# A change to a kernel

A Trainium2 kernel in raw Bass. Each change is traced through the code before it is run; then its result is given, and at the end why.

## The inputs

The reference program's inputs, by name, type and shape:

~~~text
x: float32 [2, 256, 128]
ctx_1024: float32 [2, 512, 128]
mask_BxS2_bf1: bool [2, 512]
mask_BxS2_bk0: bool [2, 512]
L0_attn_Wq: float32 [128, 128]
L0_attn_Aq: float32 [128, 8]
L0_attn_Bq: float32 [8, 128]
L0_attn_Wk: float32 [128, 128]
L0_attn_Ak: float32 [128, 8]
L0_attn_Bk: float32 [8, 128]
L0_attn_Wv: float32 [128, 128]
L0_attn_Av: float32 [128, 8]
L0_attn_Bv: float32 [8, 128]
L0_attn_Wp: float32 [128, 128]
L0_xattn_ln1_s: float32 [128]
L0_xattn_ln1_b: float32 [128]
L0_xattn_lnc_s: float32 [128]
L0_xattn_lnc_b: float32 [128]
L0_xattn_Wq: float32 [128, 1024]
L0_xattn_Wkv: float32 [128, 2048]
L0_xattn_null_kv: float32 [2, 64]
L0_xattn_Wo: float32 [1024, 128]
L0_xattn_lno_s: float32 [128]
L0_xattn_lno_b: float32 [128]
L0_ffn_gate_w: float32 [8, 128]
L0_ffn_balance_bias: float32 [8]
L0_ffn_w1: float32 [8, 256, 128]
L0_ffn_w2: float32 [8, 128, 256]
L1_attn_Wq: float32 [128, 128]
L1_attn_bq: float32 [128]
L1_attn_Wk: float32 [128, 128]
L1_attn_bk: float32 [128]
L1_attn_Wv: float32 [128, 128]
L1_attn_bv: float32 [128]
L1_attn_Wo: float32 [128, 128]
L1_attn_bo: float32 [128]
L1_xattn_Wq: float32 [128, 128]
L1_xattn_bq: float32 [128]
L1_xattn_Wk: float32 [128, 128]
L1_xattn_bk: float32 [128]
L1_xattn_Wv: float32 [128, 128]
L1_xattn_bv: float32 [128]
L1_xattn_Wo: float32 [128, 128]
L1_xattn_bo: float32 [128]
L1_ffn_gate_w: float32 [64, 128]
L1_ffn_gate_b: float32 [64]
L1_ffn_w1: float32 [64, 88, 128]
L1_ffn_w2: float32 [64, 128, 88]
L1_ffn_w3: float32 [64, 88, 128]
L1_ffn_ws1: float32 [176, 128]
L1_ffn_ws2: float32 [128, 176]
L1_ffn_ws3: float32 [176, 128]
~~~

## The kernel

This version passes the check below. Parts that the changes do not touch are left out, as marked.

~~~python
from contextlib import ExitStack
import numpy as np
import concourse.bass as bass
from concourse import mybir
P = 128
B, T, S2 = 2, 256, 512
N = B * T
NT = N // P
H = 16
DH = P // H
XC = 8
XD = 64
E0, F0, K0 = 8, 256, 2
E1, F1, K1, CAP = 64, 88, 6, 64
W = 64
PAD = T + W
EPS_POST, EPS_X = 1e-5, 1e-6
BIG = 1e30
BLK = 384
F32, F16, BF16, U8 = mybir.dt.float32, mybir.dt.float16, mybir.dt.bfloat16, mybir.dt.uint8
ALU = mybir.AluOpType
ACT = mybir.ActivationFunctionType
AX = mybir.AxisListType.X
ds = bass.ds
COLS = ["ln1_s", "ln1_b", "lnc_s", "lnc_b", "a1_bq", "a1_bk", "a1_bv", "x1_bq", "x1_bk", "x1_bv"]
ROWS = ["lno_s", "lno_b", "a1_bo", "x1_bo"]
C_ID, C_HM, C_SL, C_REL, C_WIN, C_NH, C_HALF, C_LT = 0, 128, 144, 160, 544, 1056, 1184, 1186
C_ALL = C_LT + E0 * E0
G_CUM, G_ONE, G_SLOT = 0, 128, 640
G_ALL = 640 + E1 * CAP
def shape_constants():
    p = np.arange(P)
    c = np.zeros((P, C_ALL), np.float32)
    c[:, C_ID:C_ID + P] = np.eye(P)
    c[:, C_HM:C_HM + H] = p[:, None] // DH == np.arange(H)
    start = 2.0 ** -0.5
    c[:, C_SL:C_SL + H] = -np.float32(start * start ** np.arange(H))
    j = np.arange(P)
    near = np.where(j[None] <= p[:, None], p[:, None] - j[None], -1e34)
    c[:, C_REL:C_REL + BLK] = np.concatenate([near, p[:, None] - j[None] + P, near], 1)
    win = np.zeros((P, 4, P), np.float32)
    win[:W, 0::2, :W] = 1e9
    c[:, C_WIN:C_WIN + 512] = win.reshape(P, 512)
    heads = np.zeros((P, XC, H), np.float32)
    for k in range(XC):
        heads[:XD, k, 2 * k] = 1
        heads[XD:, k, 2 * k + 1] = 1
    c[:, C_NH:C_NH + P] = heads.reshape(P, P)
    c[:, C_HALF:C_HALF + 2] = p[:, None] // XD == np.arange(2)
    c[:, C_LT:C_ALL] = (np.arange(E0)[None] < np.arange(E0)[:, None]).reshape(1, E0 * E0)
    g = np.zeros((P, G_ALL), np.float16)
    g[:, G_CUM:G_CUM + P] = p[:, None] <= j[None]
    g[:, G_ONE:G_ONE + 512] = 1
    g[:, G_SLOT:G_SLOT + E1 * CAP] = np.arange(E1 * CAP)[None] // E1 + 1
    return c, g
def decoder(nc, x, ctx, mask_x0, mask_x1, consts, halfs, cols, rows, gate_rows, lora, w_a0, w_x0, wo_x0, null_kv,
            gate0, w_e0, w_a1, w_x1, gate1, w13_e1, w2_e1, ws13, ws2, out):
    with ExitStack() as stack:
        def sb(name, shape, dt=F32):
            return stack.enter_context(nc.sbuf_tensor(name, shape, dt))
        def sem(name):
            return stack.enter_context(nc.semaphore(name))
        ps = stack.enter_context(nc.psum_tensor("ps", [P, 8, 512], F32))
        PT_BANK, O_BANK, Y_BANK = 4, 6, 7
        cs = sb("cs", [P, C_ALL])
        hs = sb("hs", [P, G_ALL], F16)
        vec = sb("vec", [P, len(COLS)])
        row = sb("row", [P, len(ROWS), P])
        grow = sb("grow", [P, E0 + E1])
        ident = cs[:, C_ID:C_ID + P]
        lora_sb = sb("lora_sb", [8, 6, P])
        wa0 = sb("wa0", [P, 4, P])
        wa1 = sb("wa1", [P, 4, P])
        wx1 = sb("wx1", [P, 4, P])
        x0ring = sb("x0ring", [P, 2, 3, P])
        nkv = sb("nkv", [P, 2])
        wo_all = sb("wo_all", [P, XC, P])
        g0w = sb("g0w", [P, E0])
        g1w = sb("g1w", [P, E1])
        e0w = sb("e0w", [P, E0, 2, F0])
        ws13_sb = sb("ws13_sb", [P, 4, F1])
        ws2_sb = sb("ws2_sb", [F1, 2, P])
        RING = 4
# ... lines 84 to 87 left out
        X = sb("X", [P, NT, P])
        XB = sb("XB", [P, NT, P])
        R = sb("R", [P, NT, P])
        XT = sb("XT", [P, N])
        XN = sb("XN", [P, NT, P])
        XTP = sb("XTP", [P, B, PAD])
        C = sb("C", [P, 8, P])
        CN = sb("CN", [P, 8, P])
        CNT = sb("CNT", [P, B * S2])
        CT = sb("CT", [P, N])
        QT = sb("QT", [P, N])
        KT = sb("KT", [P, B * PAD])
        V = sb("V", [P, 8, P])
        OT = sb("OT", [P, N])
        Kh = sb("Kh", [P, 2, B * PAD])
        VM = P + 16
        Vh = sb("Vh", [P, 2, 8, VM])
        region = sb("region", [P, 8192])
        def part_of(buffer, first, **sizes):
            names = " ".join(sizes)
            width = int(np.prod(list(sizes.values())))
            return buffer[:, first:first + width].rearrange(f"p ({names}) -> p {names}", **sizes)
        NS = part_of(region, 0, i=2, c=1024)
        PR = part_of(region, 2048, i=2, c=1024)
        PTS = part_of(region, 4096, i=2, c=1024)
        NM = sb("NM", [P, 2, 4])
        MN = sb("MN", [P, 2, 4])
        RS = sb("RS", [P, 2, 4])
        RI = sb("RI", [P, 2, 4])
# ... lines 117 to 126 left out
        region2 = sb("region2", [P, 5120])
        QC = part_of(region2, 0, i=2, c=N)
        KC = part_of(region2, 1024, i=2, c=B * S2)
        VC = part_of(region2, 3072, i=2, t=8, c=P)
        OC = sb("OC", [P, 2, N])
        nk2 = sb("nk2", [P, 2])
        nv16 = sb("nv16", [P, XC, H])
        nvo = sb("nvo", [H, P])
        SN = sb("SN", [P, 2, NT, 2])
        DN = sb("DN", [P, 2, 2])
        PN = sb("PN", [P, 2, 2])
        TS = sb("TS", [P, 2, 2])
        PNN = sb("PNN", [P, NT, H])
        PNT = sb("PNT", [H, N])
# ... lines 141 to 153 left out
        MC = sb("MC", [P, B])
        MVB = sb("MVB", [P, B])
# ... lines 156 to 159 left out
        MX = sb("MX", [P, NT])
        NMX = sb("NMX", [P, NT])
        SX = sb("SX", [P, NT])
        EX = part_of(CNf, 0, t=NT, e=E1)
        SC = part_of(CNf, 256, t=NT, e=E1)
        SB = part_of(CNf, 512, t=NT, e=E1)
        T8 = sb("T8", [P, NT, 8])
        GTM = part_of(CNf, 768, t=NT, e=E1)
        EQM = part_of(npf, 0, t=NT, e=E1)
        LEAD = E1 // 2
        SCAN = sb("SCAN", [P, 2, NT, LEAD + E1])
        ROOM = sb("ROOM", [P, NT])
        SEL = part_of(npf, 256, t=NT, e=E1)
        SELh = sb("SELh", [P, NT, E1], F16)
        WT = part_of(npf, 512, t=NT, e=E1)
        XH = sb("XH", [P, NT, P], F16)
        XL = sb("XL", [P, NT, P], F16)
        QS = sb("QS", [P, NT, E1], F16)
        PH = region[:].bitcast(F16).rearrange("p (t s e) -> p t s e", t=NT, s=CAP)
        XBT = part_of(region2, 0, e=E1, s=CAP)
        e0f = e0w[:].rearrange("p e k f -> p (e k f)")
        ZG = part_of(e0f[0:F1, :], 0, k=2, n=N)
        ZH = part_of(e0f[0:F1, :], 1024, k=2, n=N)
        PM = part_of(e0f, 2048, i=2, n=N)
        GG = sb("GG", [F1, 2, 2 * CAP])
        HG = sb("HG", [F1, 2, 2 * CAP])
        PW = sb("PW", [P, 2, NT, 2 * CAP])
        YS = sb("YS", [P, 2, P])
# ... lines 188 to 197 left out
            wo_all = sem("load_wo_all")
# ... lines 199 to 202 left out
        const_ready = sem("const_ready")
# ... lines 204 to 239 left out
        class x0:
# ... lines 241 to 244 left out
            q = sem("x0_q")
            k = sem("x0_k")
            v = sem("x0_v")
            sn = sem("x0_sn")
            oc = sem("x0_oc")
            scores = sem("x0_scores")
            neg = sem("x0_neg")
# ... lines 252 to 280 left out
        SEL_DONE = 19
        LAST = 3
        def run_steps(eng, steps, step, before=4, unroll=2):
            for t in range(before):
                step(t, t % 2)
            with eng.Fori(before // unroll, steps // unroll) as i:
                for k in range(unroll):
                    step(unroll * i + k, k % 2)
            for t in range(steps, steps + LAST):
                step(t, t % 2)
        def run_pairs(eng, pair):
            for t in range(RING):
                pair(t, t)
            with eng.Fori(1, PAIRS // RING) as i:
                for r in range(RING):
                    pair(RING * i + r, r)
            for t in range(PAIRS, PAIRS + 2):
                pair(t, t % RING)
        def known(t):
            return isinstance(t, int)
# ... lines 301 to 339 left out
        PAIRS = E1 // 2
# ... lines 341 to 394 left out
            def root(n):
                pool.wait_ge(const_ready, 1)
                pool.wait_ge(ln_var, n + 1)
                nc.gpsimd.tensor_tensor(rstd[:], ve[:], mhalf[:], ALU.pow).then_inc(ln_rstd, 1)
# ... lines 399 to 463 left out
        def _(pe):
            def turn(n, k, bank=Y_BANK):
                for t in range(NT):
                    last = nc.tensor.transpose(ps[:, bank, t * P:(t + 1) * P], k[:, t, :], ident)
                last.then_inc(turned, 1)
# ... lines 469 to 530 left out
            def out_proj(s, w):
                pe.wait_ge(s.act_out, 3)
                for t in range(NT):
                    last = nc.tensor.matmul(ps[:, Y_BANK, t * P:(t + 1) * P], OT[:, t * P:(t + 1) * P], w[:, 3, :],
                                            start=True, stop=True)
                last.then_inc(s.proj, 1)
# ... lines 537 to 554 left out
            pe.wait_ge(ld.halfs, 16)
            pe.wait_ge(const_ready, 1)
            head_steps(a0)
            out_proj(a0, wa0)
# ... lines 559 to 566 left out
                    last.then_inc(turned, 1)
            pe.wait_ge(x0.null_w, 1)
            pe.wait_ge(ld.wo_all, 16)
            for c in range(XC):
                last = nc.tensor.matmul(ps[0:H, 3, 0:P], nv16[:, c, :], wo_all[:, c, :],
                                        start=(c == 0), stop=(c == XC - 1))
            last.then_inc(x0.nvo_ps, 1)
            def project_q(c, p):
                pe.wait_ge(x0.w_odd if p else x0.w_even, 16 * (c // 2 + 1) if known(c) else (c - p) * 8 + 16)
                nc.tensor.matmul(ps[:, 0, :], x0ring[:, p, 0, :], XT[:], start=True, stop=True).then_inc(x0.q_ps, 1)
            def project_k(c, p):
                for b in range(B):
                    last = nc.tensor.matmul(ps[:, 2 + b, :], x0ring[:, p, 1, :], CNT[:, b * S2:(b + 1) * S2],
                                            start=True, stop=True)
                last.then_inc(x0.k_ps, 1)
            def project_v(c, p):
                for t in range(8):
                    last = nc.tensor.matmul(ps[:, t // 4, (t % 4) * P:(t % 4 + 1) * P], CNT[:, t * P:(t + 1) * P],
                                            x0ring[:, p, 2, :], start=True, stop=True)
                last.then_inc(x0.v_ps, 1)
            def null_scores(c, p):
                pe.wait_ge(x0.q, c + 1)
                for t in range(NT):
                    last = nc.tensor.matmul(ps[:, 2, 2 * t:2 * t + 2], QC[:, p, t * P:(t + 1) * P], nk2[:],
                                            start=True, stop=True)
                last.then_inc(x0.sn_ps, 1)
            def out_chunk(c, p):
                for t in range(NT):
                    nc.tensor.matmul(ps[:, Y_BANK, t * P:(t + 1) * P], OC[:, p, t * P:(t + 1) * P],
                                            wo_all[:, ds(c, 1), :].rearrange("p a d -> p (a d)"),
                                            start=False, stop=False, skip_group_check=True)
            def unit(c, cp, j, last_chunk=False):
                u, p = 4 * c + j, j % 2
                if not known(u) or u < 4 * XC:
                    if j == 0:
                        pe.wait_ge(x0.v, c + 1)
                    elif j == 1:
                        pe.wait_ge(x0.sn, c + 1)
                    elif last_chunk:
                        pe.wait_ge(x0.neg, u - 1)
                    else:
                        pe.wait_ge(x0.k if j == 3 else x0.q, c + 2)
                    b, r = j // 2, XD * p
                    for k in range(2):
                        last = nc.tensor.matmul(ps[:, 2 * p + k, :], QC[r:r + XD, cp, b * T + k * P:b * T + (k + 1) * P],
                                                KC[r:r + XD, cp, b * S2:(b + 1) * S2], start=True, stop=True)
                    last.then_inc(x0.scores, 1)
                if not known(u) or 2 <= u < 4 * XC + 2:
                    pe.wait_ge(x0.probs, u - 1)
                    if not known(u) or u >= 3:
                        pe.wait_ge(x0.flip_act, u - 2)
                        pe.wait_ge(x0.flip_dve, u - 2)
                    for kt in range(4):
                        for k in range(2):
                            last = nc.tensor.transpose(
                                ps[:, PT_BANK + kt // 2, (kt % 2) * T + k * P:(kt % 2) * T + (k + 1) * P],
                                PR[:, p, k * S2 + kt * P:k * S2 + (kt + 1) * P], ident)
                    last.then_inc(x0.flipped, 1)
                if not known(u) or u >= 3:
                    vp, w = (cp, 0) if j == 3 else (1 - cp, j + 1)
                    pe.wait_ge(x0.flip_act, u - 2)
                    pe.wait_ge(x0.flip_dve, u - 2)
                    if j == 3 and (not known(c) or c >= 1):
                        pe.wait_ge(x0.oc, c)
                        out_chunk(c - 1, 1 - cp)
                    b, r = w // 2, XD * (w % 2)
                    if j < 3 or not known(c) or c < XC:
                        for kt in range(4):
                            last = nc.tensor.matmul(ps[r:r + XD, O_BANK, b * T:(b + 1) * T],
                                                    VC[:, vp, 4 * b + kt, r:r + XD],
                                                    PTS[:, 1 - p, kt * T:(kt + 1) * T],
                                                    start=(kt == 0), stop=(kt == 3))
                        last.then_inc(x0.heads, 1)
                if not known(u) or u < 4 * XC:
                    if j == 1 and not last_chunk:
                        pe.wait_ge(x0.neg, 4 * c + 1)
                        project_q(c + 1, 1 - cp)
                        pe.wait_ge(x0.neg, 4 * c + 2)
                        project_k(c + 1, 1 - cp)
                    if j == 3 and not last_chunk:
                        pe.wait_ge(x0.neg, 4 * c + 3)
                        project_v(c + 1, 1 - cp)
                        pe.wait_ge(x0.neg, 4 * c + 4)
                        null_scores(c + 1, 1 - cp)
# ... lines 651 to 668 left out
                unit(XC - 2 + j // 4, j // 4, j % 4, last_chunk=j >= 4)
            for j in range(3):
                unit(XC, 0, j)
            pe.wait_ge(x0.oc, XC)
            out_chunk(XC - 1, 1)
            pe.wait_ge(x0.probs, 4 * XC)
            for t in range(NT):
                last = nc.tensor.transpose(ps[0:H, 0, t * P:(t + 1) * P], PNN[:, t, :], ident)
            last.then_inc(x0.pnt_ps, 1)
            pe.wait_ge(x0.pnt, 1)
            pe.wait_ge(x0.nvo, 1)
            for t in range(NT):
# ... lines 681 to 692 left out
            def hidden(e):
                for k in range(2):
                    if e >= 2:
                        pe.wait_ge(e0.silu, 2 * (e - 2) + k + 1)
                    nc.tensor.matmul(ps[:, 2 * (e % 2) + k, :], e0w[:, e, 0, k * P:(k + 1) * P], XT[:],
                                     start=True, stop=True).then_inc(e0.hidden, 1)
# ... lines 699 to 823 left out
        def _(act):
# ... lines 825 to 849 left out
            def heads_out(s, bias):
                act.wait_ge(s.heads, H)
                nc.scalar.activation(OT[:], ps[:, O_BANK, :], ACT.Identity, bias=bias).then_inc(s.act_out, 1)
# ... lines 853 to 858 left out
            head_steps(a0)
            act.wait_ge(const_ready, 1)
            heads_out(a0, zcol[:])
            act.wait_ge(ld.vectors, 48)
# ... lines 863 to 866 left out
            act.wait_ge(turned, 4)
            nc.scalar.copy(CT[:], ps[:, 2, :]).then_inc(turned_out, 1)
            act.wait_ge(x0.nvo_ps, 1)
            nc.scalar.copy(nvo[:], ps[0:H, 3, 0:P]).then_inc(x0.nvo, 1)
            act.wait_ge(turned, 5)
            nc.scalar.activation(XT[:], ps[:, Y_BANK, :], ACT.Identity, bias=vec[:, 1:2],
                                 scale=vec[:, 0:1]).then_inc(turned_out, 1)
            def q_out(c, p):
                act.wait_ge(x0.q_ps, c + 1)
                nc.scalar.mul(QC[:, p, :], ps[:, 0, :], -H ** -0.5).then_inc(x0.q, 1)
            def k_out(c, p):
                act.wait_ge(x0.k_ps, c + 1)
                nc.scalar.copy(KC[:, p, :].rearrange("p (b k) -> p b k", b=B), ps[:, 2:4, :]).then_inc(x0.k, 1)
            def v_out(c, p):
                act.wait_ge(x0.v_ps, c + 1)
                nc.scalar.copy(VC[:, p, :, :].rearrange("p (b t) d -> p b (t d)", b=2), ps[:, 0:2, :]).then_inc(x0.v, 1)
            def unit(c, cp, j, last_chunk=False):
                u, p = 4 * c + j, j % 2
                if not known(u) or u < 4 * XC:
                    act.wait_ge(x0.peak, u + 1)
                    if not known(u) or u >= 2:
                        act.wait_ge(x0.flipped, u - 1)
                    for k in range(2):
                        nc.scalar.activation(PR[:, p, k * S2:(k + 1) * S2], NS[:, p, k * S2:(k + 1) * S2], ACT.Exp,
                                             bias=NM[:, p, k:k + 1], scale=-1.0, accum_out=RS[:, p, k:k + 1])
                    nc.scalar.activation(PN[:, p, :], DN[:, p, :], ACT.Exp).then_inc(x0.exps, 1)
                if not known(u) or 2 <= u < 4 * XC + 2:
                    act.wait_ge(x0.flipped, u - 1)
                    if not known(u) or u >= 4:
                        act.wait_ge(x0.heads, u - 3)
                    nc.scalar.copy(PTS[:, p, 0:512], ps[:, PT_BANK, :]).then_inc(x0.flip_act, 1)
                if (not known(u) or u < 4 * XC) and not last_chunk:
                    if j == 1:
                        q_out(c + 1, 1 - cp)
                        k_out(c + 1, 1 - cp)
                    if j == 3:
                        v_out(c + 1, 1 - cp)
                if j == 2 and (not known(c) or c >= 1):
                    act.wait_ge(x0.heads, 4 * c)
                    nc.scalar.copy(OC[:, 1 - cp, :], ps[:, O_BANK, :]).then_inc(x0.oc, 1)
            q_out(0, 0)
            k_out(0, 0)
            v_out(0, 0)
# ... lines 910 to 913 left out
                    unit(2 * i + j // 4, j // 4, j % 4)
            for j in range(8):
                unit(XC - 2 + j // 4, j // 4, j % 4, last_chunk=j >= 4)
            for j in range(3):
                unit(XC, 0, j)
            act.wait_ge(x0.pnt_ps, 1)
            nc.scalar.copy(PNT[:], ps[0:H, 0, :]).then_inc(x0.pnt, 1)
            act.wait_ge(turned, 6)
            nc.scalar.copy(XT[:], ps[:, 0, :]).then_inc(turned_out, 1)
            act.wait_ge(e0.route, 1)
            nc.scalar.activation(EZ0[:], Z0[:], ACT.Exp, scale=-1.0).then_inc(e0.ez, 1)
# ... lines 925 to 930 left out
            act.wait_ge(turned, 7)
            nc.scalar.copy(XTP[:, :, W:], ps[:, Y_BANK, :].rearrange("p (b t) -> p b t", b=B)).then_inc(turned_out, 1)
            act.wait_ge(a1.proj, 1)
            act.wait_ge(x1m.bq, 1)
            nc.scalar.activation(QT[:], ps[:, 0, :], ACT.Identity, bias=scaled_bq[:, 0:1],
                                 scale=DH ** -0.5).then_inc(a1.act_out, 1)
            act.wait_ge(a1.proj, 3)
            nc.scalar.copy(V[:].rearrange("p (b t) d -> p b (t d)", b=2), ps[:, 2:4, :]).then_inc(a1.act_out, 1)
            head_steps(a1)
            heads_out(a1, vec[:, 6:7])
            act.wait_ge(x1.proj, 2)
            nc.scalar.copy(V[:, 0:NT, :], ps[:, 2, :].rearrange("p (t d) -> p t d", t=NT)).then_inc(x1.act_out, 1)
            act.wait_ge(x1m.mean_ps, 1)
            nc.scalar.copy(MC[:], ps[:, 3, 0:B]).then_inc(x1m.mean, 1)
# ... lines 945 to 985 left out
        def _(dve):
            def norm(n, src, dst, eps):
                if n:
                    dve.wait_ge(ln_done, n)
                for t in range(NT):
                    last = nc.vector.bn_stats(st[:, t, :], src[:, t, :])
                last.then_inc(ln_chain, 1)
                dve.wait_ge(ln_chain, 2 * n + 1)
                for t in range(NT):
                    last = nc.vector.bn_aggr(mv[:, t, :], st[:, t, :])
                last.then_inc(ln_chain, 1)
                dve.wait_ge(ln_chain, 2 * n + 2)
                nc.vector.tensor_scalar(ve[:], mv[:, :, 1], eps, None, ALU.add).then_inc(ln_var, 1)
                dve.wait_ge(ln_rstd, n + 1)
                for t in range(NT):
                    last = nc.vector.tensor_scalar(dst[:, t, :], src[:, t, :], mv[:, t, 0:1], rstd[:, t:t + 1],
                                                   ALU.subtract, ALU.mult)
                last.then_inc(ln_done, 1)
            def head_steps(s, slopes=False):
                window = s.kind == "window"
                n_neg = 3 if s.kind == "padded" else 2
                def step(t, p):
# ... lines 1008 to 1033 left out
                    if not known(t) or 1 <= t < H + 1:
# ... lines 1035 to 1043 left out
                        for a, w, k in parts:
                            last = nc.vector.tensor_scalar(PR[:, q, a:a + w], PR[:, q, a:a + w], RI[:, q, k:k + 1],
                                                           None, ALU.mult)
                        last.then_inc(s.probs, 1)
                    if (not known(t) or 2 <= t < H + 2) and not window:
                        dve.wait_ge(s.flipped, t - 1)
                        if not known(t) or t >= 4:
                            dve.wait_ge(s.heads, t - 3)
                        nc.vector.tensor_copy(PTS[:, p, BLK:2 * BLK], ps[:, PT_BANK + 1, 0:BLK]).then_inc(s.flip_dve, 1)
                run_steps(dve, H, step)
            dve.wait_ge(weff_ps, 1)
            dve.wait_ge(ld.w_a0, 16)
            nc.vector.scalar_tensor_tensor(wa0[:, 0:3, :], ps[:, 0, 0:3 * P].rearrange("p (k d) -> p k d", k=3), 2.0,
                                           wa0[:, 0:3, :], ALU.mult, ALU.add).then_inc(weff, 1)
            dve.wait_ge(a0.proj, 2)
            nc.vector.tensor_copy(KT[:, 0:N], ps[:, 2, :]).then_inc(a0.k_out, 1)
            dve.wait_ge(ld.ctx, 16)
            norm(0, C[:, 0:4], CN[:, 0:4], EPS_X)
            norm(1, C[:, 4:8], CN[:, 4:8], EPS_X)
            dve.wait_ge(ld.nkv, 16)
            nc.vector.tensor_scalar(nk2[:], cs[:, C_HALF:C_HALF + 2], nkv[:, 0:1], None, ALU.mult)
            nc.vector.tensor_scalar(nv16[:].rearrange("p c h -> p (c h)"), cs[:, C_NH:C_NH + P], nkv[:, 1:2], None,
                                    ALU.mult).then_inc(x0.null_w, 1)
            dve.wait_ge(ld.mask, 32)
            nc.vector.tensor_scalar(negpad[:], maskb[:, 0], -BIG, BIG, ALU.mult, ALU.add).then_inc(x0.negpad, 1)
            head_steps(a0, slopes=True)
            dve.wait_ge(a0.proj, 4)
            nc.vector.tensor_tensor(R[:], ps[:, Y_BANK, :].rearrange("p (t d) -> p t d", t=NT), X[:],
                                    ALU.add).then_inc(a0.resid, 1)
            dve.wait_ge(a0.resid, 1)
            norm(2, R, X, EPS_POST)
            dve.wait_ge(ln_done, 3)
            norm(3, X, XN, EPS_X)
            dve.wait_ge(x0.negpad, 1)
            def null_out(c, p):
                dve.wait_ge(x0.sn_ps, c + 1)
                nc.vector.tensor_copy(SN[:, p], ps[:, 2, 0:2 * NT].rearrange("p (t h) -> p t h", t=NT)
                                      ).then_inc(x0.sn, 1)
            def unit(c, cp, j, last_chunk=False):
                u, p = 4 * c + j, j % 2
                b = j // 2
                if not known(u) or u < 4 * XC:
                    if j == 0:
                        dve.wait_ge(x0.sn, c + 1)
                    dve.wait_ge(x0.scores, u + 1)
                    ns = NS[:, p, :].rearrange("p (k s) -> p k s", k=2)
                    null = SN[:, cp, 2 * b:2 * b + 2, p]
                    nc.vector.tensor_copy(NM[:, p, 0:2], null)
                    for k in range(2):
                        last = nc.vector.tensor_tensor_reduce(out=ns[:, k, :], in0=ps[:, 2 * p + k, :],
                                                              in1=negpad[:, b, :], scale=1.0, scalar=3e38,
                                                              op0=ALU.add, op1=ALU.min, accum_out=MN[:, p, k:k + 1])
                    last.then_inc(x0.neg, 1)
                    dve.wait_ge(x0.neg, u + 1)
                    nc.vector.tensor_tensor(NM[:, p, 0:2], MN[:, p, 0:2], NM[:, p, 0:2], ALU.min).then_inc(x0.low, 1)
                    dve.wait_ge(x0.low, u + 1)
                    nc.vector.tensor_tensor(DN[:, p, :], NM[:, p, 0:2], null, ALU.subtract).then_inc(x0.peak, 1)
                    if j == 3 and not last_chunk:
                        null_out(c + 1, 1 - cp)
                if not known(u) or 1 <= u < 4 * XC + 1:
                    q = 1 - p
                    pb, pc = ((j - 1) // 2, c) if j else (1, c - 1)
                    dve.wait_ge(x0.exps, u)
                    nc.vector.tensor_tensor(TS[:, q, :], RS[:, q, 0:2], PN[:, q, :], ALU.add).then_inc(x0.sums, 1)
                    dve.wait_ge(x0.sums, 2 * u - 1)
                    nc.vector.reciprocal(RI[:, q, 0:2], TS[:, q, :]).then_inc(x0.sums, 1)
                    dve.wait_ge(x0.sums, 2 * u)
                    dve.wait_ge(const_ready, 1)
                    nc.vector.tensor_tensor(PNN[:, 2 * pb:2 * pb + 2, ds(2 * pc + q, 1)], PN[:, q, :].unsqueeze(2),
                                            RI[:, q, 0:2].unsqueeze(2), ALU.mult)
                    for k in range(2):
                        last = nc.vector.tensor_scalar(PR[:, q, k * S2:(k + 1) * S2], PR[:, q, k * S2:(k + 1) * S2],
                                                       RI[:, q, k:k + 1], None, ALU.mult)
                    last.then_inc(x0.probs, 1)
                if not known(u) or 2 <= u < 4 * XC + 2:
                    dve.wait_ge(x0.flipped, u - 1)
                    if not known(u) or u >= 4:
                        dve.wait_ge(x0.heads, u - 3)
                    nc.vector.tensor_copy(PTS[:, p, 512:1024], ps[:, PT_BANK + 1, :]).then_inc(x0.flip_dve, 1)
            null_out(0, 0)
            for j in range(8):
                unit(j // 4, j // 4, j % 4)
# ... lines 1126 to 1136 left out
            nc.vector.tensor_tensor(R[:], XN[:], row[:, 0, :].unsqueeze(1).broadcast_to([P, NT, P]),
                                    ALU.mult).then_inc(x0.affine, 1)
            dve.wait_ge(x0.affine, 1)
            dve.wait_ge(x0.base, 1)
            nc.vector.tensor_tensor(R[:], R[:], XB[:], ALU.add).then_inc(x0.affine, 1)
            dve.wait_ge(x0.affine, 2)
            norm(5, R, X, EPS_POST)
            chained = [0]
            def then(ins):
                chained[0] += 1
                ins.then_inc(e0.comb, 1)
                dve.wait_ge(e0.comb, chained[0])
            def by_expert(a):
                return a.unsqueeze(3).broadcast_to([P, NT, E0, E0])
            def by_rival(a):
                return a.unsqueeze(2).broadcast_to([P, NT, E0, E0])
# ... lines 1153 to 1224 left out
            def each(a):
                return a.unsqueeze(2).broadcast_to([P, NT, E1])
            chosen = [0]
            def then1(ins):
                chosen[0] += 1
                ins.then_inc(e1.sel, 1)
                dve.wait_ge(e1.sel, chosen[0])
# ... lines 1232 to 1298 left out
def kernel(**inputs):
    import concourse.bacc as bacc
    from concourse.bass_utils import run_bass_kernel_spmd
    def a(name):
        return np.asarray(inputs[name])
    def t(name):
        return a(name).T
    consts, halfs = shape_constants()
    zeros = np.zeros
    arrays = {
# ... lines 1309 to 1322 left out
        "w_x0": np.stack([a("L0_xattn_Wq").reshape(P, XC, P).transpose(1, 0, 2),
                          a("L0_xattn_Wkv")[:, :XC * P].reshape(P, XC, P).transpose(1, 0, 2),
                          a("L0_xattn_Wkv")[:, XC * P:].reshape(P, XC, P).transpose(1, 0, 2)], 2),
        "wo_x0": a("L0_xattn_Wo").reshape(XC, P, P).transpose(1, 0, 2),
        "null_kv": np.concatenate([t("L0_xattn_null_kv")] * 2),
        "gate0": t("L0_ffn_gate_w"),
        "w_e0": np.stack([a("L0_ffn_w1").transpose(2, 0, 1),
# ... lines 1330 to 1340 left out
    for name, v in arrays.items():
        arrays[name] = v = np.ascontiguousarray(v)
        args.append(nc.dram_tensor(f"in_{name}", v.shape, mybir.dt.from_np(v.dtype), kind="ExternalInput").ap())
    result = nc.dram_tensor("out_0", (N, P), F32, kind="ExternalOutput").ap()
# ... lines 1345 to 1348 left out
~~~

## The check

Each version is built for the chip and then run in the instruction-level simulator with its race detector on. The run must end, and the outputs must be finite and agree with the reference within bounds. A version can fail by a data race, a semaphore race, a deadlock, NaN or inf, wrong values, a read of memory that it has not written, or a refusal by the build. The simulator fills memory that was never written with NaN and refuses most reads of bytes that still belong to an earlier tile.

## Change 1, to the kernel above

~~~diff
--- before.py
+++ after.py
@@ -24,10 +24,11 @@
 ds = bass.ds
 COLS = ["ln1_s", "ln1_b", "lnc_s", "lnc_b", "a1_bq", "a1_bk", "a1_bv", "x1_bq", "x1_bk", "x1_bv"]
 ROWS = ["lno_s", "lno_b", "a1_bo", "x1_bo"]
-C_ID, C_HM, C_SL, C_REL, C_WIN, C_NH, C_HALF, C_LT = 0, 128, 144, 160, 544, 1056, 1184, 1186
+C_ID, C_HM, C_SL, C_REL, C_WIN, C_NH, C_HALF, C_LT = 0, 128, 144, 160, 544, 1056, 1312, 1314
 C_ALL = C_LT + E0 * E0
-G_CUM, G_ONE, G_SLOT = 0, 128, 640
-G_ALL = 640 + E1 * CAP
+G_CUM, G_ONE, G_ID, G_SLOT = 0, 128, 640, 768
+G_ALL = G_SLOT + E1 * CAP
+V_UP, PR_UP = 64.0, 2048.0
 def shape_constants():
     p = np.arange(P)
     c = np.zeros((P, C_ALL), np.float32)
@@ -41,16 +42,13 @@
     win = np.zeros((P, 4, P), np.float32)
     win[:W, 0::2, :W] = 1e9
     c[:, C_WIN:C_WIN + 512] = win.reshape(P, 512)
-    heads = np.zeros((P, XC, H), np.float32)
-    for k in range(XC):
-        heads[:XD, k, 2 * k] = 1
-        heads[XD:, k, 2 * k + 1] = 1
-    c[:, C_NH:C_NH + P] = heads.reshape(P, P)
+    c[:XD, C_NH:C_NH + H * H] = np.eye(H).reshape(1, H * H)
     c[:, C_HALF:C_HALF + 2] = p[:, None] // XD == np.arange(2)
     c[:, C_LT:C_ALL] = (np.arange(E0)[None] < np.arange(E0)[:, None]).reshape(1, E0 * E0)
     g = np.zeros((P, G_ALL), np.float16)
     g[:, G_CUM:G_CUM + P] = p[:, None] <= j[None]
     g[:, G_ONE:G_ONE + 512] = 1
+    g[:, G_ID:G_ID + P] = np.eye(P)
     g[:, G_SLOT:G_SLOT + E1 * CAP] = np.arange(E1 * CAP)[None] // E1 + 1
     return c, g
 def decoder(nc, x, ctx, mask_x0, mask_x1, consts, halfs, cols, rows, gate_rows, lora, w_a0, w_x0, wo_x0, null_kv,
@@ -68,13 +66,14 @@
         row = sb("row", [P, len(ROWS), P])
         grow = sb("grow", [P, E0 + E1])
         ident = cs[:, C_ID:C_ID + P]
+        ident16 = hs[:, G_ID:G_ID + P]
         lora_sb = sb("lora_sb", [8, 6, P])
         wa0 = sb("wa0", [P, 4, P])
         wa1 = sb("wa1", [P, 4, P])
         wx1 = sb("wx1", [P, 4, P])
         x0ring = sb("x0ring", [P, 2, 3, P])
         nkv = sb("nkv", [P, 2])
-        wo_all = sb("wo_all", [P, XC, P])
+        wo_all = sb("wo_all", [P, H, P])
         g0w = sb("g0w", [P, E0])
         g1w = sb("g1w", [P, E1])
         e0w = sb("e0w", [P, E0, 2, F0])
@@ -127,10 +126,15 @@
         region2 = sb("region2", [P, 5120])
         QC = part_of(region2, 0, i=2, c=N)
         KC = part_of(region2, 1024, i=2, c=B * S2)
-        VC = part_of(region2, 3072, i=2, t=8, c=P)
-        OC = sb("OC", [P, 2, N])
+        VC = region2[:, 3072:5120].bitcast(F16).rearrange("p (i t h two d) -> p i t h two d", i=2, t=8, h=2, two=2)
+        PRH, PRL = (region[:, 6144 + 1024 * k:7168 + 1024 * k].bitcast(F16).rearrange("p (i c) -> p i c", i=2)
+                    for k in range(2))
+        PTH, PTL = (region[:, 4096 + 1024 * k:5120 + 1024 * k].bitcast(F16).rearrange("p (i c) -> p i c", i=2)
+                    for k in range(2))
+        PT16 = ps[:, PT_BANK:PT_BANK + 2, :].bitcast(F16)
+        OC = sb("OC", [P, 2, 2, N])
         nk2 = sb("nk2", [P, 2])
-        nv16 = sb("nv16", [P, XC, H])
+        nv16 = part_of(region, 6144, a=H, b=H)
         nvo = sb("nvo", [H, P])
         SN = sb("SN", [P, 2, NT, 2])
         DN = sb("DN", [P, 2, 2])
@@ -245,6 +249,8 @@
             q = sem("x0_q")
             k = sem("x0_k")
             v = sem("x0_v")
+            v_low = sem("x0_v_low")
+            high = sem("x0_high")
             sn = sem("x0_sn")
             oc = sem("x0_oc")
             scores = sem("x0_scores")
@@ -567,9 +573,9 @@
                     last.then_inc(turned, 1)
             pe.wait_ge(x0.null_w, 1)
             pe.wait_ge(ld.wo_all, 16)
-            for c in range(XC):
-                last = nc.tensor.matmul(ps[0:H, 3, 0:P], nv16[:, c, :], wo_all[:, c, :],
-                                        start=(c == 0), stop=(c == XC - 1))
+            for h in range(H):
+                last = nc.tensor.matmul(ps[0:H, 3, 0:P], nv16[:, h, :], wo_all[:, h, :],
+                                        start=(h == 0), stop=(h == H - 1))
             last.then_inc(x0.nvo_ps, 1)
             def project_q(c, p):
                 pe.wait_ge(x0.w_odd if p else x0.w_even, 16 * (c // 2 + 1) if known(c) else (c - p) * 8 + 16)
@@ -591,15 +597,17 @@
                                             start=True, stop=True)
                 last.then_inc(x0.sn_ps, 1)
             def out_chunk(c, p):
-                for t in range(NT):
-                    nc.tensor.matmul(ps[:, Y_BANK, t * P:(t + 1) * P], OC[:, p, t * P:(t + 1) * P],
-                                            wo_all[:, ds(c, 1), :].rearrange("p a d -> p (a d)"),
-                                            start=False, stop=False, skip_group_check=True)
+                for k in range(2):
+                    for t in range(NT):
+                        nc.tensor.matmul(ps[:, Y_BANK, t * P:(t + 1) * P], OC[:, p, k, t * P:(t + 1) * P],
+                                         wo_all[:, ds(2 * c + k, 1), :].rearrange("p a d -> p (a d)"),
+                                         start=False, stop=False, skip_group_check=True)
             def unit(c, cp, j, last_chunk=False):
                 u, p = 4 * c + j, j % 2
                 if not known(u) or u < 4 * XC:
                     if j == 0:
                         pe.wait_ge(x0.v, c + 1)
+                        pe.wait_ge(x0.v_low, c + 1)
                     elif j == 1:
                         pe.wait_ge(x0.sn, c + 1)
                     elif last_chunk:
@@ -612,31 +620,31 @@
                                                 KC[r:r + XD, cp, b * S2:(b + 1) * S2], start=True, stop=True)
                     last.then_inc(x0.scores, 1)
                 if not known(u) or 2 <= u < 4 * XC + 2:
-                    pe.wait_ge(x0.probs, u - 1)
-                    if not known(u) or u >= 3:
-                        pe.wait_ge(x0.flip_act, u - 2)
-                        pe.wait_ge(x0.flip_dve, u - 2)
-                    for kt in range(4):
-                        for k in range(2):
-                            last = nc.tensor.transpose(
-                                ps[:, PT_BANK + kt // 2, (kt % 2) * T + k * P:(kt % 2) * T + (k + 1) * P],
-                                PR[:, p, k * S2 + kt * P:k * S2 + (kt + 1) * P], ident)
-                    last.then_inc(x0.flipped, 1)
-                if not known(u) or u >= 3:
+                    for part, (src, ready, used) in enumerate(((PRH, x0.high, x0.flip_act), (PRL, x0.probs, x0.flip_dve))):
+                        pe.wait_ge(ready, u - 1)
+                        if not known(u) or u >= 3:
+                            pe.wait_ge(used, u - 2)
+                        for kt in range(4):
+                            for k in range(2):
+                                last = nc.tensor.transpose(PT16[:, part, kt * T + k * P:kt * T + (k + 1) * P],
+                                                           src[:, p, k * S2 + kt * P:k * S2 + (kt + 1) * P], ident16)
+                        last.then_inc(x0.flipped, 1)
+                if (not known(u) or u >= 3) and (j < 3 or not known(c) or c < XC):
                     vp, w = (cp, 0) if j == 3 else (1 - cp, j + 1)
-                    pe.wait_ge(x0.flip_act, u - 2)
-                    pe.wait_ge(x0.flip_dve, u - 2)
-                    if j == 3 and (not known(c) or c >= 1):
-                        pe.wait_ge(x0.oc, c)
-                        out_chunk(c - 1, 1 - cp)
-                    b, r = w // 2, XD * (w % 2)
-                    if j < 3 or not known(c) or c < XC:
+                    b, h = w // 2, w % 2
+                    if not known(u) or u >= 4:
+                        pe.wait_ge(x0.oc, u - 3)
+                    for part, (src, ready) in enumerate(((PTH, x0.flip_act), (PTL, x0.flip_dve))):
+                        pe.wait_ge(ready, u - 2)
                         for kt in range(4):
-                            last = nc.tensor.matmul(ps[r:r + XD, O_BANK, b * T:(b + 1) * T],
-                                                    VC[:, vp, 4 * b + kt, r:r + XD],
-                                                    PTS[:, 1 - p, kt * T:(kt + 1) * T],
-                                                    start=(kt == 0), stop=(kt == 3))
-                        last.then_inc(x0.heads, 1)
+                            last = nc.tensor.matmul(ps[:, O_BANK, 0:T],
+                                                    VC[:, vp, 4 * b + kt, h].rearrange("p two d -> p (two d)"),
+                                                    src[:, 1 - p, kt * T:(kt + 1) * T],
+                                                    start=(kt == 0 and part == 0), stop=(kt == 3 and part == 1))
+                    last.then_inc(x0.heads, 1)
+                if j == 0 and (not known(c) or c >= 2):
+                    pe.wait_ge(x0.oc, 4 * c - 4)
+                    out_chunk(c - 2, cp)
                 if not known(u) or u < 4 * XC:
                     if j == 1 and not last_chunk:
                         pe.wait_ge(x0.neg, 4 * c + 1)
@@ -669,7 +677,7 @@
                 unit(XC - 2 + j // 4, j // 4, j % 4, last_chunk=j >= 4)
             for j in range(3):
                 unit(XC, 0, j)
-            pe.wait_ge(x0.oc, XC)
+            pe.wait_ge(x0.oc, 4 * XC)
             out_chunk(XC - 1, 1)
             pe.wait_ge(x0.probs, 4 * XC)
             for t in range(NT):
@@ -879,31 +887,33 @@
                 nc.scalar.copy(KC[:, p, :].rearrange("p (b k) -> p b k", b=B), ps[:, 2:4, :]).then_inc(x0.k, 1)
             def v_out(c, p):
                 act.wait_ge(x0.v_ps, c + 1)
-                nc.scalar.copy(VC[:, p, :, :].rearrange("p (b t) d -> p b (t d)", b=2), ps[:, 0:2, :]).then_inc(x0.v, 1)
+                nc.scalar.mul(VC[:, p, :, :, 0, :].rearrange("p t h d -> p (t h) d"),
+                              ps[:, 0:2, :].rearrange("p b (t d) -> p (b t) d", d=XD), V_UP).then_inc(x0.v, 1)
             def unit(c, cp, j, last_chunk=False):
                 u, p = 4 * c + j, j % 2
+                if not known(u) or u >= 4:
+                    act.wait_ge(x0.heads, u - 3)
+                    nc.scalar.mul(OC[:, 1 - cp, p, (j // 2) * T:(j // 2 + 1) * T],
+                                  ps[:, O_BANK, 0:T], 1 / (V_UP * PR_UP)).then_inc(x0.oc, 1)
                 if not known(u) or u < 4 * XC:
                     act.wait_ge(x0.peak, u + 1)
                     if not known(u) or u >= 2:
-                        act.wait_ge(x0.flipped, u - 1)
+                        act.wait_ge(x0.probs, u - 1)
                     for k in range(2):
                         nc.scalar.activation(PR[:, p, k * S2:(k + 1) * S2], NS[:, p, k * S2:(k + 1) * S2], ACT.Exp,
                                              bias=NM[:, p, k:k + 1], scale=-1.0, accum_out=RS[:, p, k:k + 1])
                     nc.scalar.activation(PN[:, p, :], DN[:, p, :], ACT.Exp).then_inc(x0.exps, 1)
                 if not known(u) or 2 <= u < 4 * XC + 2:
-                    act.wait_ge(x0.flipped, u - 1)
+                    act.wait_ge(x0.flipped, 2 * u - 3)
                     if not known(u) or u >= 4:
                         act.wait_ge(x0.heads, u - 3)
-                    nc.scalar.copy(PTS[:, p, 0:512], ps[:, PT_BANK, :]).then_inc(x0.flip_act, 1)
+                    nc.scalar.copy(PTH[:, p, :], PT16[:, 0, :]).then_inc(x0.flip_act, 1)
                 if (not known(u) or u < 4 * XC) and not last_chunk:
                     if j == 1:
                         q_out(c + 1, 1 - cp)
                         k_out(c + 1, 1 - cp)
                     if j == 3:
                         v_out(c + 1, 1 - cp)
-                if j == 2 and (not known(c) or c >= 1):
-                    act.wait_ge(x0.heads, 4 * c)
-                    nc.scalar.copy(OC[:, 1 - cp, :], ps[:, O_BANK, :]).then_inc(x0.oc, 1)
             q_out(0, 0)
             k_out(0, 0)
             v_out(0, 0)
@@ -914,10 +924,10 @@
                     unit(2 * i + j // 4, j // 4, j % 4)
             for j in range(8):
                 unit(XC - 2 + j // 4, j // 4, j % 4, last_chunk=j >= 4)
-            for j in range(3):
+            for j in range(4):
                 unit(XC, 0, j)
             act.wait_ge(x0.pnt_ps, 1)
-            nc.scalar.copy(PNT[:], ps[0:H, 0, :]).then_inc(x0.pnt, 1)
+            nc.scalar.mul(PNT[:], ps[0:H, 0, :], 1 / PR_UP).then_inc(x0.pnt, 1)
             act.wait_ge(turned, 6)
             nc.scalar.copy(XT[:], ps[:, 0, :]).then_inc(turned_out, 1)
             act.wait_ge(e0.route, 1)
@@ -1062,7 +1072,7 @@
             norm(1, C[:, 4:8], CN[:, 4:8], EPS_X)
             dve.wait_ge(ld.nkv, 16)
             nc.vector.tensor_scalar(nk2[:], cs[:, C_HALF:C_HALF + 2], nkv[:, 0:1], None, ALU.mult)
-            nc.vector.tensor_scalar(nv16[:].rearrange("p c h -> p (c h)"), cs[:, C_NH:C_NH + P], nkv[:, 1:2], None,
+            nc.vector.tensor_scalar(nv16[:].rearrange("p c h -> p (c h)"), cs[:, C_NH:C_NH + H * H], nkv[:, 1:2], None,
                                     ALU.mult).then_inc(x0.null_w, 1)
             dve.wait_ge(ld.mask, 32)
             nc.vector.tensor_scalar(negpad[:], maskb[:, 0], -BIG, BIG, ALU.mult, ALU.add).then_inc(x0.negpad, 1)
@@ -1079,9 +1089,18 @@
                 dve.wait_ge(x0.sn_ps, c + 1)
                 nc.vector.tensor_copy(SN[:, p], ps[:, 2, 0:2 * NT].rearrange("p (t h) -> p t h", t=NT)
                                       ).then_inc(x0.sn, 1)
+            def value_low(c, p):
+                dve.wait_ge(x0.v, c + 1)
+                nc.vector.scalar_tensor_tensor(VC[:, p, :, :, 1, :].rearrange("p t h d -> p (t h) d"),
+                                               ps[:, 0:2, :].rearrange("p b (t d) -> p (b t) d", d=XD), V_UP,
+                                               VC[:, p, :, :, 0, :].rearrange("p t h d -> p (t h) d"),
+                                               ALU.mult, ALU.subtract).then_inc(x0.v_low, 1)
             def unit(c, cp, j, last_chunk=False):
                 u, p = 4 * c + j, j % 2
                 b = j // 2
+                if j == 0 and (not known(c) or 1 <= c < XC):
+                    value_low(c, cp)
+                    null_out(c, cp)
                 if not known(u) or u < 4 * XC:
                     if j == 0:
                         dve.wait_ge(x0.sn, c + 1)
@@ -1098,28 +1117,35 @@
                     nc.vector.tensor_tensor(NM[:, p, 0:2], MN[:, p, 0:2], NM[:, p, 0:2], ALU.min).then_inc(x0.low, 1)
                     dve.wait_ge(x0.low, u + 1)
                     nc.vector.tensor_tensor(DN[:, p, :], NM[:, p, 0:2], null, ALU.subtract).then_inc(x0.peak, 1)
-                    if j == 3 and not last_chunk:
-                        null_out(c + 1, 1 - cp)
                 if not known(u) or 1 <= u < 4 * XC + 1:
                     q = 1 - p
                     pb, pc = ((j - 1) // 2, c) if j else (1, c - 1)
                     dve.wait_ge(x0.exps, u)
-                    nc.vector.tensor_tensor(TS[:, q, :], RS[:, q, 0:2], PN[:, q, :], ALU.add).then_inc(x0.sums, 1)
+                    for k in range(2):
+                        last = nc.vector.tensor_scalar(TS[:, q, k:k + 1], RS[:, q, k:k + 1], PN[:, q, k:k + 1], 1 / PR_UP,
+                                                       ALU.add, ALU.mult)
+                    last.then_inc(x0.sums, 1)
                     dve.wait_ge(x0.sums, 2 * u - 1)
                     nc.vector.reciprocal(RI[:, q, 0:2], TS[:, q, :]).then_inc(x0.sums, 1)
                     dve.wait_ge(x0.sums, 2 * u)
-                    dve.wait_ge(const_ready, 1)
+                    for k in range(2):
+                        last = nc.vector.tensor_scalar(PRH[:, q, k * S2:(k + 1) * S2], PR[:, q, k * S2:(k + 1) * S2],
+                                                       RI[:, q, k:k + 1], None, ALU.mult)
+                    last.then_inc(x0.high, 1)
                     nc.vector.tensor_tensor(PNN[:, 2 * pb:2 * pb + 2, ds(2 * pc + q, 1)], PN[:, q, :].unsqueeze(2),
                                             RI[:, q, 0:2].unsqueeze(2), ALU.mult)
+                    dve.wait_ge(x0.high, u)
                     for k in range(2):
-                        last = nc.vector.tensor_scalar(PR[:, q, k * S2:(k + 1) * S2], PR[:, q, k * S2:(k + 1) * S2],
-                                                       RI[:, q, k:k + 1], None, ALU.mult)
+                        last = nc.vector.scalar_tensor_tensor(PRL[:, q, k * S2:(k + 1) * S2], PR[:, q, k * S2:(k + 1) * S2],
+                                                              RI[:, q, k:k + 1], PRH[:, q, k * S2:(k + 1) * S2],
+                                                              ALU.mult, ALU.subtract)
                     last.then_inc(x0.probs, 1)
                 if not known(u) or 2 <= u < 4 * XC + 2:
-                    dve.wait_ge(x0.flipped, u - 1)
+                    dve.wait_ge(x0.flipped, 2 * u - 2)
                     if not known(u) or u >= 4:
                         dve.wait_ge(x0.heads, u - 3)
-                    nc.vector.tensor_copy(PTS[:, p, 512:1024], ps[:, PT_BANK + 1, :]).then_inc(x0.flip_dve, 1)
+                    nc.vector.tensor_copy(PTL[:, p, :], PT16[:, 1, :]).then_inc(x0.flip_dve, 1)
+            value_low(0, 0)
             null_out(0, 0)
             for j in range(8):
                 unit(j // 4, j // 4, j % 4)
@@ -1323,7 +1349,7 @@
         "w_x0": np.stack([a("L0_xattn_Wq").reshape(P, XC, P).transpose(1, 0, 2),
                           a("L0_xattn_Wkv")[:, :XC * P].reshape(P, XC, P).transpose(1, 0, 2),
                           a("L0_xattn_Wkv")[:, XC * P:].reshape(P, XC, P).transpose(1, 0, 2)], 2),
-        "wo_x0": a("L0_xattn_Wo").reshape(XC, P, P).transpose(1, 0, 2),
+        "wo_x0": np.concatenate([a("L0_xattn_Wo").reshape(H, XD, P).transpose(1, 0, 2)] * 2),
         "null_kv": np.concatenate([t("L0_xattn_null_kv")] * 2),
         "gate0": t("L0_ffn_gate_w"),
         "w_e0": np.stack([a("L0_ffn_w1").transpose(2, 0, 1),
~~~

### Trace

1. The hunks in order.
- Constants: `C_NH` widens to 256 columns (1056..1312), `C_HALF`=1312, `C_LT`=1314. `hs` gains `G_ID` at 640 and `G_SLOT` moves to 768.
- `wo_all` becomes [P,16,P]. `ident16` is added.
- `VC` becomes fp16 over region2 3072..5120. `PRH`/`PRL` take region 6144..8192, `PTH`/`PTL` take 4096..6144, and `PT16` views banks 4 and 5. `OC` is [P,2,2,N]; `nv16` moves to region 6144..6400.
- Semaphores `x0.v_low` and `x0.high` are new.
- PE: 16 null matmuls, two matmul sets per output chunk, two transposes sets per unit, heads into bank 6 columns 0:T.
- ACT: `v_out` scaled, `OC` copied per unit, waits moved, one extra tail unit, `PNT` scaled.
- DVE: `value_low`, `null_out` moved, high and low probabilities, one `const_ready` wait removed.
- Host: `wo_x0` stacked twice.

2. Constants and the null path. `np.eye(16)` flattened gives 256 values, so 1056+256=1312 agrees with `C_HALF`. Only rows 0..63 are nonzero. `nv16[p,h,h']` is the null value at h=h', and `wo_all[:, h, :]` holds Wo rows 64h..64h+63 in its first half. The 16 matmuls therefore give `nvo[h']` once; the duplicated lower half meets zeros. The host array is [64,16,128] twice, so [128,16,128], the shape of `wo_all`.

3. Does another writer hit `nv16` before PE reads it? DVE writes it before `head_steps(a0)`. NS, PR and PTS end at 2048, 4096 and 6144, and the a0 PTS copy ends at column 2*BLK=768 of 1024. Lines 117 to 126, where further views may lie, are left out. `PRH` later overwrites these bytes at DVE unit 1, after `dve.wait_ge(x0.scores, 1)`. PE issued the null matmuls before those scores, and the Trainium skill's TensorE page states that matmuls start and complete in program order. No overlap is visible.

4. View sizes. 2048 fp32 columns of `VC` are 4096 halves = 2*8*2*2*64. For V, source (b t) has stride 64 with 16 entries, and destination (t h) has stride 128 with 16 entries; index 2t+h on both sides. Each `PRH` view is 1024 words = 2048 halves = 2*1024. `PT16` part 0 is exactly bank 4 and part 1 bank 5. Offsets kt*256+k*128 are even and runs are 128, so fp16 transposes land on whole 4-byte words, as the PSUM page requires. Nothing but PE writes halves into PSUM; ACT and DVE only read them.

5. V projection, banks 0 and 1. ACT reads after `v_ps`, then DVE `value_low` waits `x0.v` c+1 and reads the same banks, so the two never overlap. The next writer is PE scores at j=0, which waits both `x0.v` and `x0.v_low` at c+1. Bank 2: `null_out(c)` now runs at DVE unit 4c, and PE j=1 waits `x0.sn` c+1 before writing bank 2. For c=0 both are called before the units; c=8 is excluded by `1 <= c < XC`.

6. Can `v_low` close a cycle? PE unit 8 needs v_low=3 from the start of DVE unit 8. DVE must have finished unit 7, which needs flipped 12 and heads 4. PE unit 7 brings flipped to 2*6=12, and heads 4 came from PE unit 6. `value_low(2)` needs v=3 from ACT unit 7, fed by `project_v` at PE unit 7; `null_out(2)` needs sn_ps=3 from the same unit. All lie before PE unit 8.

7. Heads and `OC`. PE unit u raises heads to u-2: at u=3, 1; at u=8, 6; at u=34, 32. ACT unit u waits heads u-3 and raises oc to u-3. PE unit u waits oc u-3 before rewriting bank 6: at u=4, oc 1, from ACT unit 4, fed by PE unit 3. ACT has by then finished unit 3, whose `v_out(1)` needs PE unit 3 only. The first bank 6 write, u=3, follows `pe.wait_ge(s.act_out, 3)` in `out_proj`. Its order holds at each trip.

8. Slots of `OC`. ACT unit 8 (c=2, cp=0, j=0) holds unit 4, chunk 1, head 0, batch 0, and writes slot 1. `out_chunk(c-2, cp)` at PE unit 8 waits oc 4, chunk 0 complete, slot 0. Slot 0 is next written at ACT unit 12 after heads 9, which PE unit 11 raises, behind that chunk's matmuls. Tail: c=8 runs chunk 6 at oc 28. ACT units 32..35 give oc 29..32, the last needing heads 32 from PE unit 34. PE then takes chunk 7 from slot 1. Each chunk runs once.

9. Transposes. At PE unit u, `high` and `probs` u-1 cover unit u-2. Flipped reaches 2u-3 after part 0 and 2u-2 after part 1, as ACT and DVE wait. At u=2: 1 and 2; at u=33: 63 and 64. Bank 4 reuse waits flip_act, bank 5 flip_dve. `PTH[p]` is rewritten at ACT unit u after heads u-3, which covers unit u-4, its last reader.

10. `PR`, `PRH`, `PRL`. ACT now waits `probs` u-1 before rewriting `PR[p]`, `RS[p]` and `PN[p]`, whose readers were for unit u-2; the DVE increment follows them on a strict FIFO. `PRH[q]` at DVE unit u held unit u-3, transposed by PE unit u-1; DVE unit u-1 waited flipped 2u-4, exactly that. `PRL` reads `PRH` after `dve.wait_ge(x0.high, u)`, which the VectorE page's warning about same-engine reads calls for.

11. Is the removed `const_ready` wait missed? It stood before the `PNN` write. `norm(0)` earlier waits `ln_rstd`, which the pool raises only after `pool.wait_ge(const_ready, 1)`. The order remains by that chain.

12. Values. TS=(sum)/2048, RI=2048/sum, so probabilities reach at most 2048 in fp16. V is scaled by 64. Output rows 0..63 hold high V, rows 64..127 low V, each times high plus low P; duplicated Wo adds them. ACT divides by 64*2048, and PNT by 2048. Range overflow would need |V| above 1000, unlikely after normalised context. Each pair keeps about 22 bits.

13. Accumulation. Bank 6 starts at part 0, kt 0 and stops at part 1, kt 3, with nothing else in that bank. Y_BANK stays at `start=False`; its opening is in lines left out, and the first chunk now comes later, at unit 8 rather than 7.

14. `ident16` sits in `hs`, and PE waits `ld.halfs` before a0. The consts load wait is left out. Growth is about 8 KiB per partition (`wo_all` 4, `OC` 4, constants 0.75, minus `nv16`); the total cannot be formed.

15. Weighing: no fault is met in the printed lines. The riskiest new access is `value_low` reading banks 0 and 1 late, closed by `pe.wait_ge(x0.v_low, c + 1)`; next is bank 6 reuse, closed by `pe.wait_ge(x0.oc, u - 3)`. What remains open is space and unseen views. The forecast is a pass.

Verdict before the run: it passes the check (chance of passing: 84 in 100).

### Result

The version passed the check.

## Why change 1 passed

A near version failed with a data race:

~~~text
PsumBankConflict: PSUM bank conflict (core 0): PE WRITE(ps) and the earlier PE WRITE(ps) both use PSUM bank 3, partitions 0-31, and nothing orders them: the earlier instruction is PE instruction #255 and engine PE is only synchronized with PE instructions through #238. PSUM collision: two Tensor Engine matmuls from different row tiles (stationary operands at SBUF partitions 0 and 64, tiling mode 64x32) write the same PSUM bank quadrant (partitions 0-15 and 0-15) without ordering. The PE array runs different row tiles of one tiling mode concurrently; on trn2 this is NRT error 1004 (PSUM_COLLISION) at 4 or more fp32 columns per matmul and silently wrong sums at 1-2 columns.
[cut]
~~~

From that version to this one (the hunks that bear on the fault; 3 others are left out):

~~~diff
--- before.py
+++ after.py
@@ -25,5 +25,5 @@
 COLS = ["ln1_s", "ln1_b", "lnc_s", "lnc_b", "a1_bq", "a1_bk", "a1_bv", "x1_bq", "x1_bk", "x1_bv"]
 ROWS = ["lno_s", "lno_b", "a1_bo", "x1_bo"]
-C_ID, C_HM, C_SL, C_REL, C_WIN, C_NH, C_HALF, C_LT = 0, 128, 144, 160, 544, 1056, 1184, 1186
+C_ID, C_HM, C_SL, C_REL, C_WIN, C_NH, C_HALF, C_LT = 0, 128, 144, 160, 544, 1056, 1312, 1314
 C_ALL = C_LT + E0 * E0
 G_CUM, G_ONE, G_ID, G_SLOT = 0, 128, 640, 768
@@ -43,9 +43,5 @@
     win[:W, 0::2, :W] = 1e9
     c[:, C_WIN:C_WIN + 512] = win.reshape(P, 512)
-    heads = np.zeros((P, XC, H), np.float32)
-    for k in range(XC):
-        heads[:XD, k, 2 * k] = 1
-        heads[XD:, k, 2 * k + 1] = 1
-    c[:, C_NH:C_NH + P] = heads.reshape(P, P)
+    c[:XD, C_NH:C_NH + H * H] = np.eye(H).reshape(1, H * H)
     c[:, C_HALF:C_HALF + 2] = p[:, None] // XD == np.arange(2)
     c[:, C_LT:C_ALL] = (np.arange(E0)[None] < np.arange(E0)[:, None]).reshape(1, E0 * E0)
@@ -139,5 +135,5 @@
         OC = sb("OC", [P, 2, 2, N])
         nk2 = sb("nk2", [P, 2])
-        nv16 = sb("nv16", [P, XC, H])
+        nv16 = part_of(region, 6144, a=H, b=H)
         nvo = sb("nvo", [H, P])
         SN = sb("SN", [P, 2, NT, 2])
@@ -578,9 +574,7 @@
             pe.wait_ge(x0.null_w, 1)
             pe.wait_ge(ld.wo_all, 16)
-            for c in range(XC):
-                for k in range(2):
-                    r = XD * k
-                    last = nc.tensor.matmul(ps[0:H, 3, 0:P], nv16[r:r + XD, c, :], wo_all[r:r + XD, 2 * c + k, :],
-                                            start=(c == 0 and k == 0), stop=(c == XC - 1 and k == 1))
+            for h in range(H):
+                last = nc.tensor.matmul(ps[0:H, 3, 0:P], nv16[:, h, :], wo_all[:, h, :],
+                                        start=(h == 0), stop=(h == H - 1))
             last.then_inc(x0.nvo_ps, 1)
             def project_q(c, p):
@@ -1079,5 +1073,5 @@
             dve.wait_ge(ld.nkv, 16)
             nc.vector.tensor_scalar(nk2[:], cs[:, C_HALF:C_HALF + 2], nkv[:, 0:1], None, ALU.mult)
-            nc.vector.tensor_scalar(nv16[:].rearrange("p c h -> p (c h)"), cs[:, C_NH:C_NH + P], nkv[:, 1:2], None,
+            nc.vector.tensor_scalar(nv16[:].rearrange("p c h -> p (c h)"), cs[:, C_NH:C_NH + H * H], nkv[:, 1:2], None,
                                     ALU.mult).then_inc(x0.null_w, 1)
             dve.wait_ge(ld.mask, 32)
~~~

The easiest place to break was the null product in bank 3. `wo_all` now gives each of the 16 heads its own 64 rows, so a natural form multiplies `nv16[r:r + XD, c, :]` by `wo_all[r:r + XD, 2 * c + k, :]` with r = 0, then 64, into the same `ps[0:H, 3, 0:P]`. The near version did this. Its message names those two start partitions, tiling mode 64x32, bank 3 and partitions 0-15: two row tiles in one bank quadrant.

The deciding rule is in the message and in the Trainium skill's PSUM page: different row tiles of one tiling mode may not write one bank quadrant at the same time. Queue order on TensorE is not enough. The page measures error 1004 at 4 or more fp32 columns; this product has 128 columns.

The passing line is `nc.tensor.matmul(ps[0:H, 3, 0:P], nv16[:, h, :], wo_all[:, h, :]`. It uses all 128 rows, so there is only one row position. The sum stays right because `c[:XD, C_NH:C_NH + H * H]` leaves rows 64 to 127 zero, and the duplicated Wo rows meet those zeros. The score matmuls still use rows `r = XD * p`, but write banks `2 * p + k`: 0 and 1 for p = 0, 2 and 3 for p = 1.

On a chip. No chip run of this version is shown, and a pass in the simulator leaves that open.

The trace in hindsight. The forecast was right. Step 2 came closest: 16 matmuls over full rows, with the lower half meeting zeros. It used this only for the values and never raised row tiles, so the main risk was avoided in the code but not closed in the trace. Step 3 did follow `nv16` into `region`, and its order by `scores` holds. The recounted values agree: flipped 12 and heads 4 at unit 7, flipped 63 and 64 at unit 33, oc 29 to 32 in the tail. Steps 3, 13 and 14 rested partly on left-out lines: further views of `region`, the opening of `Y_BANK`, the loads and the space total. The pass settles the space doubt for the build and shows no reported fault in those views.

To carry over. When a contraction is split into matmuls over partial partition ranges, list the start partition and tiling mode of each matmul and its output bank and quadrant; different row tiles of one tiling mode must not accumulate into one bank quadrant without ordering. Padding to full rows with zeros keeps one row position, provided that the zeros and the matching rows are both written.
